# A change to a kernel

A Trainium2 kernel in raw Bass. Each change is traced through the code before it is run; then its result is given, and at the end why.

## The inputs

From the reference program:

~~~python
kernel_name = 'mk_gnn_preln_d2_gnn_r8_2e2e8d'
~~~

The reference program's inputs, by name, type and shape:

~~~text
x: float32 [6250, 160]
src: int32 [200000]
dst: int32 [200000]
edge_attr_3: float32 [200000, 3]
edge_attr_4: float32 [200000, 4]
edge_attr_64: float32 [200000, 64]
node_vec1: float32 [6250, 1]
L0_gnn_W_skip0: float32 [64, 96]
L0_gnn_W_skip1: float32 [32, 32]
L0_gnn_W_nl0: float32 [64, 64]
L0_gnn_W_nl1: float32 [32, 32]
L0_gnn_W_fc1: float32 [64, 64]
L0_gnn_W_fc2: float32 [64, 224]
L0_gnn_W_out_s: float32 [96, 96]
L0_gnn_W_out_v: float32 [128, 32]
L1_gnn_lin1_ws: float32 [64, 64]
L1_gnn_lin1_wv: float32 [32, 32]
L1_gnn_fc_w1: float32 [64, 64]
L1_gnn_fc_w2: float32 [64, 224]
L1_gnn_sc_ws: float32 [64, 96]
L1_gnn_sc_wv: float32 [32, 32]
L1_gnn_lin2_ws: float32 [96, 96]
L1_gnn_lin2_wv: float32 [128, 32]
~~~

## The kernel

This version passes the check below. Parts that the changes do not touch are left out, as marked.

~~~python
import numpy as np
import concourse.bass as bass
from concourse import mybir
from contextlib import ExitStack
FP32 = mybir.dt.float32
INT32 = mybir.dt.int32
ALU = mybir.AluOpType
ACT = mybir.ActivationFunctionType
AX = mybir.AxisListType
P = 125
NODES = 6250
EDGES = 200000
S_CH, V_CH = 64, 32
CH = S_CH + 3 * V_CH
# ... lines 15 to 17 left out
G = 8
GROUPS = EDGES // (P * G)
HID = 64
WCOLS = 224
MSG = 96 + 3 * 128
# ... lines 23 to 28 stand in the diff
LANES = 128
WINDOW = 128
ZERO_PARTS = 6
ZERO_COLS = ACC_ROWS // P * OUT // ZERO_PARTS
MAPS = CH + OUT
# ... lines 34 to 36 left out
def bc(ap, axis, n):
    ap = ap.unsqueeze(axis)
    shape = list(ap.shape)
    shape[axis] = n
    return ap.to_broadcast(shape)
def due(n, least=1):
    return not isinstance(n, int) or n >= least
def loop(engine, first, end, body, peel=1):
    for i in range(first, first + peel):
        body(i)
    with engine.Fori(first + peel, end) as i:
        body(i)
def exists(i):
    return not isinstance(i, int) or i >= 0
class Phase:
    pass
def allocate(nc, ctx):
    k = Phase()
    def sb(name, shape, dt=FP32):
        return ctx.enter_context(nc.sbuf_tensor(name, shape, dt))
# ... lines 57 to 63 stand in the diff
    k.iota_row = sb("iota_row", [128, WINDOW])
    k.base = sb("base", [128, GROUPS])
    k.base_i = sb("base_i", [128, GROUPS], INT32)
    k.near_i = sb("near_i", [128, GROUPS], INT32)
    k.near_rows = sb("near_rows", [128, GROUPS])
    k.moved = sb("moved", [128, GROUPS])
    k.narrow = sb("narrow", [128, 1], INT32)
# ... lines 71 to 78 left out
    k.banks = [ctx.enter_context(nc.psum_tensor(f"bank{n}", [128, BANK], FP32)) for n in range(8)]
    k.table = [nc.dram_tensor(f"table{l}", [NODES, CH], FP32).ap() for l in (0, 1)]
    k.x1 = nc.dram_tensor("x1", [P, NT * CH], FP32).ap()
    k.spans = nc.dram_tensor("spans", [GROUPS // 2, 4], FP32).ap()
    k.rhat = nc.dram_tensor("rhat", [P, GROUPS * G * 3], FP32).ap()
    k.acc = [[nc.dram_tensor(f"acc{l}_{n}", [ACC_ROWS, OUT], FP32).ap() for n in range(ACCS)]
# ... lines 85 to 89 left out
def zero_past_nodes(engine, k, layer):
    rows = k.acc[layer][0][NODES:ACC_ROWS, :].rearrange("(p t) c -> p (t c)", p=P)
    engine.dma_start(rows, k.zero[:, 0:2 * OUT]).then_inc(k.zeroed[layer], 16)
ZEROINGS = (ACCS - 1) * ZERO_PARTS + 1
def setup_phase(nc, k, w, ea3, attr, dst_col):
    ctx = ExitStack()
    with ctx:
        def sb(name, shape, dt=FP32):
            return ctx.enter_context(nc.sbuf_tensor(name, shape, dt))
        def sem(name):
            return ctx.enter_context(nc.semaphore(name))
# ... lines 101 to 107 left out
        HALF = GROUPS // 2
        dst = sb("dst", [P, GROUPS, G], INT32)
        ends_p = sb("ends_p", [P, 4, HALF])
        ends = sb("ends", [HALF, 4])
        ends_row = sb("ends_row", [128, HALF, 4])
        span = sb("span", [128, GROUPS])
        widest = sb("widest", [128, 1])
        step = sb("step", [128, GROUPS])
        least_step = sb("least_step", [128, 1])
        fits = sb("fits", [128, 1])
        iota_ri = sb("iota_ri", [128, WINDOW], INT32)
        iota_pi = sb("iota_pi", [128, 1], INT32)
        iota_p = sb("iota_p", [128, 1])
        s_cleared, s_weights, s_attr = sem("cleared"), sem("weights"), sem("attr")
        s_ea = [sem(f"ea_in{c}") for c in range(CHUNKS)]
        s_sum, s_norm, s_step, s_unit, s_stored = (
            sem("sum_sq"), sem("norm"), sem("dve_step"), sem("unit"), sem("rhat_stored"))
        s_filled, s_mask = sem("filled"), sem("masks")
        s_dst, s_ends_p, s_ends_ps, s_ends, s_spans, s_row, s_last = (
            sem("dst_in"), sem("ends_p"), sem("ends_psum"), sem("ends"), sem("spans_out"), sem("ends_row"),
            sem("last"))
        block = ctx.enter_context(nc.Block())
        @block.sync
        def _(sp):
            sp.dma_start(dst[:, :, :].rearrange("p g j -> p (g j)"), dst_col).then_inc(s_dst, 16)
            for c in range(CHUNKS):
                sp.dma_start(ea[:, c, :], ea3[:, c * EC * 3:(c + 1) * EC * 3]).then_inc(s_ea[c], 16)
            sp.dma_start(k.attr_c[:, :], attr).then_inc(s_attr, 16)
            sp.wait_ge(s_cleared, 1)
            n = 0
            for l in (0, 1):
                a, b, fc1, fc2 = k.maps_a[l], k.maps_b[l], k.fc1[l], k.fc2[l]
                t0 = 128 + 96
                for to, of in (
                    (a[0:64, 0:64], w[l]["lin_s"]), (a[0:64, 128:224], w[l]["skip_s"]),
                    (a[64:96, 64:96], w[l]["lin_v"]), (a[96:128, 96:128], w[l]["lin_v"]),
# ... lines 144 to 153 left out
                ):
                    sp.dma_start(to, of).then_inc(s_weights, 16)
                    n += 1
                for half in (0, 64):
                    for to, of, size in ((W_SS, 0, 64), (W_SV, 64, 64), (W_VV, 128, 32),
                                         (W_DOT, 160, 32), (W_CROSS, 192, 32)):
                        sp.dma_start(fc2[half:half + 64, to:to + size],
                                     w[l]["fc2"][:, of:of + size]).then_inc(s_weights, 16)
                        n += 1
            sp.wait_ge(s_ends, 4)
            sp.dma_start(k.spans, ends[:, :]).then_inc(s_spans, 16)
            sp.wait_ge(s_spans, 16)
            sp.dma_start(ends_row[:, :, :].rearrange("p g e -> p (g e)"),
                         k.spans.rearrange("(o g) e -> o (g e)", o=1).to_broadcast([128, 2 * GROUPS])
                         ).then_inc(s_row, 16)
            for c in range(CHUNKS):
                sp.wait_ge(s_unit, c + 1)
                sp.dma_start(k.rhat[:, c * EC * 3:(c + 1) * EC * 3], ea[:, c, :]).then_inc(s_stored, 16)
            sp.wait_ge(s_stored, 16 * CHUNKS)
            sp.wait_ge(s_weights, 16 * n)
            sp.wait_ge(s_attr, 16)
        n_weights = 2 * (16 + 10)
        @block.gpsimd
        def _(pool):
            pool.iota(k.trash_i[:, :], pattern=[[0, 1]], base=NODES, channel_multiplier=1).then_inc(s_mask, 1)
# ... lines 179 to 190 stand in the diff
            for c in range(CHUNKS):
                act.wait_ge(s_sum, c + 1)
                if c:
# ... lines 194 to 196 left out
        def _(pe):
            pe.wait_ge(s_mask, 5)
            pe.wait_ge(s_ends_p, 4)
            for c in range(4):
                nc.tensor.transpose(k.banks[c][0:HALF, 0:P], ends_p[:, c, :], k.ident[0:P, 0:P]).then_inc(s_ends_ps, 1)
        @block.vector
        def _(dve):
            nc.vector.memset(k.zero[:, :], 0.0)
            dve.wait_ge(s_dst, 16)
            for c in range(4):
                lo = HALF * (c % 2)
                nc.vector.tensor_reduce(ends_p[:, c, :], dst[:, lo:lo + HALF, :], AX.X,
                                        ALU.min if c < 2 else ALU.max).then_inc(s_ends_p, 1)
            for l in (0, 1):
                for weights in (k.maps_a[l], k.maps_b[l], k.fc1[l], k.map_q[l], k.map_yz[l]):
                    last = nc.vector.memset(weights[:, :], 0.0)
            last.then_inc(s_cleared, 1)
            steps = 0
            for c in range(CHUNKS):
                v = ea[:, c, :].rearrange("p (e i) -> p e i", i=3)
                dve.wait_ge(s_ea[c], 16)
                nc.vector.tensor_tensor(sq[:, :], ea[:, c, :], ea[:, c, :], ALU.mult).then_inc(s_step, 1)
                dve.wait_ge(s_step, 2 * c + 1)
                nc.vector.tensor_reduce(ss[:, :], sq[:, :].rearrange("p (e i) -> p e i", i=3), AX.X,
                                        ALU.add).then_inc(s_sum, 1)
                dve.wait_ge(s_norm, c + 1)
                nc.vector.reciprocal(inv[:, :], nrm[:, :]).then_inc(s_step, 1)
                dve.wait_ge(s_step, 2 * c + 2)
# ... lines 225 to 230 stand in the diff
                dve.wait_ge(s_ends_ps, c + 1)
                nc.vector.tensor_reduce(ends[:, c:c + 1], k.banks[c][0:HALF, 0:P], AX.X,
                                        ALU.min if c < 2 else ALU.max).then_inc(s_ends, 1)
            dve.wait_ge(s_row, 16)
            dve.wait_ge(s_last, 1)
            by_half = ends_row[:, :, :].rearrange("p g e -> p e g")
            least, greatest = by_half[:, 0:2, :], by_half[:, 2:4, :]
            def halves(x):
                return x[:, :].rearrange("p (h g) -> p h g", h=2)
            nc.vector.tensor_copy(halves(k.base), least)
            nc.vector.tensor_copy(halves(k.base_i), least)
            nc.vector.tensor_scalar(halves(k.near_i), least, float(NODES - WINDOW), None, ALU.min)
            nc.vector.tensor_scalar(halves(k.near_rows), least, float(NODES - WINDOW), iota_p[:, 0:1],
                                    ALU.min, ALU.add)
            nc.vector.tensor_tensor(halves(span), greatest, least, ALU.subtract).then_inc(s_last, 1)
            dve.wait_ge(s_last, 2)
            nc.vector.tensor_tensor(step[:, 1:GROUPS], k.base[:, 1:GROUPS], k.base[:, 0:GROUPS - 1],
                                    ALU.subtract)
            nc.vector.tensor_copy(step[:, 0:1], k.base[:, 0:1])
            nc.vector.tensor_reduce(widest[:, :], span[:, :], AX.X, ALU.max).then_inc(s_last, 1)
            dve.wait_ge(s_last, 3)
            nc.vector.tensor_scalar(k.moved[:, :], step[:, :], -1.0, iota_p[:, 0:1], ALU.mult, ALU.add)
            nc.vector.tensor_reduce(least_step[:, :], step[:, :], AX.X, ALU.min)
            nc.vector.tensor_scalar(fits[:, :], widest[:, :], float(WINDOW), None, ALU.is_lt).then_inc(s_last, 1)
            dve.wait_ge(s_last, 4)
            nc.vector.scalar_tensor_tensor(k.narrow[:, :], least_step[:, :], 0.0, fits[:, :], ALU.is_ge, ALU.mult)
            dve.wait_ge(s_weights, 16 * n_weights)
# ... lines 258 to 277 left out
def node_phase(nc, k, phase, x_in, x_out):
    combine, project = phase > 0, phase < 2
    ctx = ExitStack()
    with ctx:
        def sb(name, shape, dt=FP32):
            return ctx.enter_context(nc.sbuf_tensor(f"nodes{phase}_{name}", shape, dt))
        def sem(name):
            return ctx.enter_context(nc.semaphore(f"n{phase}_{name}"))
# ... lines 286 to 305 left out
        if project:
            std_ready, table_stored, skip_stored = sem("std_ready"), sem("table_stored"), sem("skip_stored")
            transposed, hT_ready, mapped, maps_ready = (
                sem("transposed"), sem("hT_ready"), sem("mapped"), sem("maps_ready"))
        last = phase - 1
# ... lines 311 to 329 left out
        def _(sp):
            def program(copies):
                def load(n, b):
                    sp.dma_start(x[b][:, :, :].rearrange("p t c -> p (t c)"),
                                 x_in[:, bass.ds(n * (NB * CH), NB * CH)]).then_inc(in_dma[b], 16)
                    for a in range(copies):
                        sums = k.acc[last][a][0:NODES, :].rearrange("(p t) c -> p (t c)", p=P)
# ... lines 337 to 352 left out
        def _(dve):
            def program(copies):
                def both(i):
                    for b in (0, 1):
# ... lines 357 to 359 left out
                        if combine:
# ... lines 361 to 377 left out
                            for c in range(3):
                                lo = S_CH + V_CH * c
                                ins = nc.vector.tensor_tensor(
# ... lines 381 to 415 left out
        def _(act):
# ... lines 417 to 425 left out
            def maps_out(n):
# ... lines 427 to 430 left out
                for t in range(NB):
# ... lines 432 to 435 left out
                    if phase == 1:
                        by_node = k.attr_c[:, bass.ds(n * NB + t, 1)]
                        nc.scalar.activation(maps[:, t, 0:128], bank[0:P, 0:128], ACT.Copy, scale=by_node)
                        nc.scalar.activation(maps[:, t, 128:CH], bank[0:P, MAPS_A:MAPS_A + V_CH], ACT.Copy,
                                             scale=by_node)
# ... lines 441 to 479 left out
        if project:
            @block.tensor
            def _(pe):
                def step(n):
# ... lines 484 to 486 left out
                    for t in range(NB):
# ... lines 488 to 490 left out
                        ins = nc.tensor.transpose(k.banks[bank][0:V_CH, col:col + P], h[:, t, 128:CH],
                                                  k.ident[0:P, 0:P])
                    ins.then_inc(transposed, 1)
# ... lines 494 to 496 left out
                    for t in range(NB):
                        bank = k.banks[3 + t]
                        nc.tensor.matmul(bank[0:P, 0:MAPS_A], hT_a[:, t, :], maps_a[:, :], start=True, stop=True)
                        nc.tensor.matmul(bank[0:P, MAPS_A:MAPS], hT_b[:, t, :], maps_b[:, :], start=True,
                                         stop=True).then_inc(mapped, 1)
                loop(pe, 0, STEPS, step)
def edge_phase(nc, k, layer, ef, idx, idx_rows, keycol, keys, vec, e0=None):
    ctx = ExitStack()
    with ctx:
        def sb(name, shape, dt=FP32):
            return ctx.enter_context(nc.sbuf_tensor(f"e{layer}_{name}", shape, dt))
        def two(name, shape, dt=FP32):
            return [sb(f"{name}{b}", shape, dt) for b in (0, 1)]
        def sem(name):
            return ctx.enter_context(nc.semaphore(f"e{layer}_{name}"))
        def sems(name, n=2):
            return [sem(f"{name}{m}") for m in range(n)]
        ef_in = two("ef", [128, 4 * P])
        idx_in = two("idx", [LANES, G], INT32)
        key_in = two("key", [P, G], INT32)
        keyrow = two("keyrow", [P, G, P], INT32)
        vec_in = two("vec", [P, G, 3])
        hid = two("hid", [128, 4 * P])
        wts = two("wts", [P, G, WCOLS])
        xg = two("xg", [LANES, G, CH])
        msg = two("msg", [P, G, MSG])
        same_in = two("same", [P, G, WINDOW])
        slot = two("slot", [LANES, G], INT32)
        outs = two("outs", [LANES, G, OUT])
        if layer == 1:
            e0_all = sb("e0_all", [P, GROUPS * G])
        qs = two("q", [P, G, S_CH])
        y = sb("y", [P, G, 3, V_CH])
# ... lines 530 to 540 stand in the diff
        by_e = sb("by_e", [P, G, 3, V_CH])
        if layer == 0:
            hot = two("hot", [WINDOW, G * P])
            xw = two("xw", [WINDOW, CH])
            row_of = two("row_of", [WINDOW, G * P], INT32)
        fc1, fc2 = k.fc1[layer], k.fc2[layer]
        out_s, out_v = k.out_s[layer], k.out_v[layer]
        same = [x[:, :, :].rearrange("p g e -> p (g e)")[:, 0:G * P].rearrange("p (g e) -> p g e", e=P)
                for x in same_in]
        agg_sb = two("agg_sb", [128, MSG])
        winT = two("winT", [128, 4, WINDOW])
        win_outs = two("win_outs", [WINDOW, OUT])
        moved_in = two("moved_in", [WINDOW, WINDOW])
        relative = sb("relative", [P, G])
        hid_ps = k.banks[0]
        w_ps, turned_ps, mapped_ps, sums_ps, x_ps = k.banks[1:3], k.banks[3:5], k.banks[5], k.banks[6], k.banks[7]
        agg_ps = k.banks[3:5]
        win_T_ps, win_out_ps = k.banks[5], k.banks[6]
        indexed, features, loaded, gathered = sems("indexed"), sems("features"), sems("loaded"), sems("gathered")
        keyed = sems("keyed")
# ... lines 561 to 567 stand in the diff
        if layer == 0:
            hot_ready = sem("hot_ready")
            x_psum, x_ready = sem("x_psum"), sem("x_ready")
            rows_in, window_in = sems("rows_in"), sems("window_in")
        added = [sems(f"added{b}_", G) for b in (0, 1)]
        passed, went_on, lanes_set = sem("passed"), sem("went_on"), sem("lanes_set")
        win_added = [added[0][0], added[1][0]]
        win_agg = [added[0][1], added[1][1]]
        moved_ready = added[0][2]
        summed = [added[0][3], added[1][3]]
        q_ready, spread = slotted, finished
        if layer == 1:
            e0_in = sem("e0_in")
        level, side_level = sem("level"), sem("side_level")
        LAST = GROUPS // 2 - 1
# ... lines 583 to 591 left out
        def pair(i, b, q):
            return i * 8 + (4 * b + q)
        def rounds(i, b, r):
            return (i * 2 + b) * len(X_ROUNDS) + r
        def before(i, b):
            return (i, 0) if b else (i - 1, 1)
        @block.sync
        def _(sp):
            def program(x_window, windowed):
                def load_early(i, b):
                    g = i * 2 + b
                    if not x_window:
                        if due(i):
                            sp.wait_ge(gathered[b], i * (16 * G))
                        sp.dma_start(idx_in[b][0:P, :], idx[:, bass.ds(g * G, G)]).then_inc(indexed[b], 16)
                    if due(i):
                        sp.wait_ge(hid_psum[b], i)
                    sp.dma_start(ef_in[b][:, :], ef[bass.ds(g * 128, 128), :]).then_inc(features[b], 16)
                def load_vectors(i, b):
                    g = i * 2 + b
                    if windowed:
                        if due(i):
                            sp.wait_ge(messages[b], i)
                        sp.dma_start(key_in[b][:, :], keycol[:, bass.ds(g * G, G)]).then_inc(keyed[b], 16)
                        if due(i):
                            sp.wait_ge(spread, i * 2 + (b - 1))
# ... lines 618 to 624 stand in the diff
                    g, b = i * 2 + (b - 1), 1 - b
# ... lines 626 to 632 stand in the diff
                    if due(i):
                        sp.wait_ge(hot_ready, i * 2 + (b - 1))
                    sp.dma_start(row_of[b][:, :],
                                 idx_rows[bass.ds(i * 2 + b, 1), :].to_broadcast([WINDOW, G * P])
                                 ).then_inc(rows_in[b], 16)
                def load_window(i, b):
                    if due(i):
                        sp.wait_ge(x_psum, (i * 2 + (b - 1)) * len(X_ROUNDS))
                        sp.sem_inc(went_on, 1)
                    first = sp.value_load(k.near_i[0:1, bass.ds(i * 2 + b, 1)], min_val=0, max_val=NODES - WINDOW)
                    sp.dma_start(xw[b][:, :], k.table[layer][bass.ds(first, WINDOW), :]).then_inc(window_in[b], 16)
                def store_window(i, b):
                    sp.wait_ge(sums_ready, i * 2 + (b + 1))
# ... lines 646 to 651 left out
                    first = sp.value_load(k.base_i[0:1, bass.ds(i * 2 + b, 1)], min_val=0, max_val=NODES - 1)
# ... lines 653 to 684 left out
                if windowed:
# ... lines 686 to 688 left out
                    for b in (0, 1):
                        sp.wait_ge(win_added[b], (LAST + 1) * 16)
# ... lines 691 to 694 left out
        def _(pool):
            def program(x_window, windowed):
# ... lines 697 to 700 left out
                def before_gathers(i, b):
                    pool.wait_ge(indexed[b], (i + 1) * 16)
                    if due(i):
                        pool.wait_ge(messages[b], i)
                    pool.sem_inc(passed, 1)
                def scatter(i, b, j):
                    if isinstance(i, int) and i + b + j == 0:
# ... lines 708 to 715 stand in the diff
                        pool.wait_ge(added[0][j + G - ACCS], (i + 1) * 16)
                    else:
                        if due(i):
                            pool.wait_ge(added[1][j + G - ACCS], i * 16)
                    pool.sem_inc(passed, 1)
                    pool.indirect_dma_start(k.acc[layer][j % ACCS],
                                            bass.IndirectOffsetOnAxis(ap=slot[b][:, j:j + 1], axis=0),
                                            outs[b][:, j, :], None, compute_op=ALU.add).then_inc(added[b][j], 16)
# ... lines 724 to 748 left out
                for b in (0, 1):
                    for j in range(G):
                        pool.wait_ge(added[b][j], (LAST + 1) * 16)
            choose(pool, program)
        @block.tensor
        def _(pe):
            def program(x_window, windowed):
# ... lines 756 to 761 left out
                def weights(i, b, q):
# ... lines 763 to 767 left out
                    for j in (0, 1):
                        cols = (2 * (q % 2) + j) * P
                        ins = nc.tensor.matmul(w_ps[q % 2][0:P, j * WCOLS:(j + 1) * WCOLS],
                                               hid[b][half:half + 64, cols:cols + P], fc2[half:half + 64, :],
                                               start=True, stop=True)
                    ins.then_inc(w_psum[q % 2], 1)
                def spread_x(i, b, r):
# ... lines 775 to 779 left out
                    for m, j in enumerate(X_ROUNDS[r]):
                        ins = nc.tensor.matmul(x_ps[0:P, m * CH:(m + 1) * CH], hot[b][:, j * P:(j + 1) * P],
                                               xw[b][:, :], start=True, stop=True)
                    ins.then_inc(x_psum, 1)
                def turn(i, b, q):
                    if q == 0:
                        pe.wait_ge(messages[b], i + 1)
                    if due(i) or b or q:
                        pe.wait_ge(turned_ready, pair(i, b, q) * 2)
                    for j in (0, 1):
                        for c, (lo, size) in enumerate(((0, 96), (96, 128), (224, 128))):
                            ins = nc.tensor.transpose(turned_ps[j][0:size, c * P:(c + 1) * P],
                                                      msg[b][:, 2 * q + j, lo:lo + size], k.ident[0:P, 0:P])
                        ins.then_inc(turned_psum, 1)
                def map_pair(i, b, q):
                    pe.wait_ge(turned_ready, pair(i, b, q) * 2 + 2)
                    if due(i) or b or q:
                        pe.wait_ge(mapped_ready, pair(i, b, q))
                    for j in (0, 1):
# ... lines 799 to 802 left out
                        ins = nc.tensor.matmul(to[:, 160:224], turned[j][:, 2, :], k.map_yz[layer][:, :],
                                               start=True, stop=True)
                    ins.then_inc(mapped_psum, 1)
                def sum_pair(i, b, q):
                    if q == 0:
                        pe.wait_ge(finished, i * 2 + (b + 1))
# ... lines 809 to 816 stand in the diff
                    if j == 0:
                        pe.wait_ge(messages[b], i + 1)
                        pe.wait_ge(spread, i * 2 + (b + 1))
                        if due(i):
                            pe.wait_ge(win_agg[b], i)
                    ins = nc.tensor.matmul(agg_ps[b][:, 0:MSG], same_in[b][:, j, :], msg[b][:, j, :],
                                           start=j == 0, stop=j == G - 1)
                    if j == G - 1:
                        ins.then_inc(summed[b], 1)
                def transposes(i, b):
                    pe.wait_ge(win_agg[b], i + 1)
                    if due(i) or b:
                        pe.wait_ge(turned_ready, i * 2 + b)
                    for c in range(4):
                        lo = 0 if c == 0 else 96 + 128 * (c - 1)
                        ins = nc.tensor.transpose(win_T_ps[:, c * WINDOW:(c + 1) * WINDOW],
                                                  agg_sb[b][:, lo:lo + 128], k.ident[:, :])
                    ins.then_inc(turned_psum, 1)
                def map_window(i, b):
                    pe.wait_ge(turned_ready, i * 2 + (b + 1))
                    if due(i) or b:
                        pe.wait_ge(sums_ready, i * 2 + b)
# ... lines 839 to 845 left out
                    for c in range(3):
                        lo = 96 + V_CH * c
                        ins = nc.tensor.matmul(win_out_ps[:, lo:lo + V_CH], winT[b][:, 1 + c, :], out_v[:, :],
                                               start=False, stop=c == 2)
                    ins.then_inc(sums_psum, 1)
                def windows(i, b, next_weights):
                    last = before(i, b)
# ... lines 853 to 860 left out
                def pairs(i, b, next_hidden, next_weights):
                    one = before(i, b)
                    two = before(*one)
                    for q in range(4):
                        last = (i, b, q - 1) if q else (*one, 3)
# ... lines 866 to 882 left out
                def slot(i, b, ahead_too=True):
# ... lines 884 to 909 left out
        def _(act):
            def program(x_window, windowed):
                def hidden(i, b):
# ... lines 913 to 915 left out
                    else:
                        nc.scalar.activation(hid[b][:, :], hid_ps[:, 0:4 * P], ACT.Silu,
                                             scale=HID ** -0.5).then_inc(hid_ready[b], 1)
                def weights(i, b, q):
# ... lines 920 to 925 left out
                    if layer == 1:
                        for j in (0, 1):
                            nc.scalar.activation(to[:, j, 0:W_SV], of[:, j, 0:W_SV], ACT.Copy,
                                                 scale=e0_all[:, bass.ds((i * 2 + b) * G + (2 * q + j), 1)])
                        to, of = to[:, :, W_SV:WCOLS], of[:, :, W_SV:WCOLS]
                    nc.scalar.activation(to, of, ACT.Copy).then_inc(w_ready[q % 2], 1)
                def spread_q(i, b, tiles):
                    if 0 in tiles:
                        act.wait_ge(q_ready, i * 2 + (b + 1))
                    for j in tiles:
                        for c in range(3):
                            lo = 96 + 128 * c
                            ins = nc.scalar.activation(msg[b][:, j, lo:lo + S_CH], qs[b][:, j, :], ACT.Copy,
                                                       scale=vec_in[b][:, j, c:c + 1])
                    if G - 1 in tiles:
                        ins.then_inc(spread, 1)
                def x_out(i, b, r):
                    tiles = X_ROUNDS[r]
                    act.wait_ge(x_psum, rounds(i, b, r) + 1)
                    nc.scalar.activation(xg[b][0:P, tiles[0]:tiles[-1] + 1, :].rearrange("p j c -> p (j c)"),
                                         x_ps[0:P, 0:len(tiles) * CH], ACT.Copy).then_inc(x_ready, 1)
                def turned_out(i, b, q):
                    if due(i) or b or q:
                        act.wait_ge(mapped_psum, pair(i, b, q))
                    for j in (0, 1):
                        act.wait_ge(turned_psum, pair(i, b, q) * 2 + (j + 1))
                        nc.scalar.activation(turned[j][0:96, 0, :], turned_ps[j][0:96, 0:P], ACT.Copy)
                        nc.scalar.activation(turned[j][:, 1:3, :].rearrange("c m e -> c (m e)"),
                                             turned_ps[j][:, P:3 * P], ACT.Copy).then_inc(turned_ready, 1)
                def mapped_out(i, b, q):
                    if due(i):
                        act.wait_ge(sums_psum, pair(i - 1, b, q) + 1)
                    act.wait_ge(mapped_psum, pair(i, b, q) + 1)
                    nc.scalar.activation(
                        mapped[b][:, 2 * q:2 * q + 2, 0:224],
                        mapped_ps[0:P, :].rearrange("p (j c) -> p j c", j=2)[:, :, 0:224],
                        ACT.Copy).then_inc(mapped_ready, 1)
                def sums_out(i, b, q):
                    if due(i):
                        act.wait_ge(added[b][2 * q], i * 16)
# ... lines 966 to 973 stand in the diff
                        nc.scalar.activation(agg_sb[b][:, :], agg_ps[b][:, 0:MSG], ACT.Copy).then_inc(win_agg[b], 1)
                    def transposed_out():
                        act.wait_ge(turned_psum, i * 2 + (b + 1))
                        nc.scalar.activation(winT[b][:, :, :].rearrange("c m e -> c (m e)"), win_T_ps[:, :],
                                             ACT.Copy).then_inc(turned_ready, 1)
                    def rows_out():
                        act.wait_ge(sums_psum, i * 2 + (b + 1))
                        if due(i):
                            act.wait_ge(win_added[b], i * 16)
                        nc.scalar.activation(win_outs[b][:, :], win_out_ps[:, 0:OUT],
                                             ACT.Copy).then_inc(sums_ready, 1)
                    return window_out, transposed_out, rows_out
                def windows(i, b, next_weights, next_spread=True):
                    last = before(i, b)
# ... lines 988 to 995 left out
                def pairs(i, b, next_hidden, next_weights):
                    one = before(i, b)
                    two = before(*one)
                    for q in range(4):
                        last = (i, b, q - 1) if q else (*one, 3)
# ... lines 1001 to 1025 left out
                def slot(i, b, ahead_too=True):
# ... lines 1027 to 1052 left out
        def _(dve):
            def program(x_window, windowed):
                tt = nc.vector.tensor_tensor
                def hot_of(i, b):
# ... lines 1057 to 1059 left out
                    nc.vector.tensor_scalar(hot[b][:, :], row_of[b][:, :],
                                            k.near_rows[:, bass.ds(i * 2 + b, 1)], None,
                                            ALU.is_equal).then_inc(hot_ready, 1)
                def moved_of(i, b):
                    if due(i):
                        dve.wait_ge(sums_psum, i * 2 + (b - 1))
                    nc.vector.tensor_scalar(moved_in[b][:, :], k.iota_row[:, :],
                                            k.moved[:, bass.ds(i * 2 + b, 1)], None,
                                            ALU.is_equal).then_inc(moved_ready, 1)
                def products(i, b, last):
                    n = i * 2 + b
                    def reached(l):
                        dve.wait_ge(level, n * 3 + l)
# ... lines 1073 to 1085 left out
                    if windowed:
# ... lines 1087 to 1091 left out
                        tt(qs[b][:, :, :], W[:, :, W_SV:W_DOT], X[:, :, 0:S_CH], ALU.mult).then_inc(q_ready, 1)
# ... lines 1093 to 1099 left out
                    tt(MV[:, :, :, 0:32], V, bc(W[:, :, W_VV:W_SV], 2, 3), ALU.mult).then_inc(level, 1)
                    if x_window and not last:
                        hot_of(i + 1, b)
                    reached(1)
                    tt(cross[:, :, 2:5:2, :], bc(y[:, :, 0, :], 2, 2), bc(e[:, :, 1:3], 3, V_CH), ALU.mult)
                    tt(cross[:, :, 1:4:2, :], bc(y[:, :, 2, :], 2, 2), bc(e[:, :, 0:2], 3, V_CH), ALU.mult)
                    tt(cross[:, :, 0, :], y[:, :, 1, :], bc(e[:, :, 2], 2, V_CH), ALU.mult)
                    tt(cross[:, :, 5, :], y[:, :, 1, :], bc(e[:, :, 0], 2, V_CH), ALU.mult)
                    ins = tt(dd[:, :, :], d[:, :, 0, :], d[:, :, 1, :], ALU.add)
                    ins.then_inc(level, 1)
                    if windowed:
                        tt(same_in[b][:, :, :], bc(k.iota_row[0:P, :], 1, G), bc(relative[:, :], 2, WINDOW),
                           ALU.is_equal)
                    reached(2)
                    tt(dd[:, :, :], dd[:, :, :], d[:, :, 2, :], ALU.add).then_inc(level, 1)
                    tt(MV[:, :, :, 32:64], cross[:, :, 0:3, :], cross[:, :, 3:6, :], ALU.subtract)
# ... lines 1116 to 1154 stand in the diff
                        if windowed:
                            if exists(before(i, b)[0]):
                                moved_of(*before(i, b))
                            continue
# ... lines 1159 to 1171 stand in the diff
                if x_window:
                    hot_of(0, 0)
                    hot_of(0, 1)
                loop(dve, 0, LAST, both, peel=2)
                both(LAST, last=True)
                if windowed:
# ... lines 1178 to 1185 stand in the diff
        "lin_v": "L0_gnn_W_nl1", "fc1": "L0_gnn_W_fc1", "fc2": "L0_gnn_W_fc2",
        "out_s": "L0_gnn_W_out_s", "out_v": "L0_gnn_W_out_v"},
    1: {"skip_s": "L1_gnn_sc_ws", "skip_v": "L1_gnn_sc_wv", "lin_s": "L1_gnn_lin1_ws",
# ... lines 1189 to 1191 left out
def build(nc, t, out):
    ctx = ExitStack()
    with ctx:
        k = allocate(nc, ctx)
        w = {l: {name: t[full] for name, full in _WEIGHTS[l].items()} for l in (0, 1)}
        setup_phase(nc, k, w, t["ea3"], t["attr"], t["dst_col"])
# ... lines 1198 to 1235 left out
~~~

## The check

Each version is built for the chip and then run in the instruction-level simulator with its race detector on. The run must end, and the outputs must be finite and agree with the reference within bounds. A version can fail by a data race, a semaphore race, a deadlock, NaN or inf, wrong values, a read of memory that it has not written, or a refusal by the build. The simulator fills memory that was never written with NaN and refuses most reads of bytes that still belong to an earlier tile.

## Change 1, to the kernel above

~~~diff
--- before.py
+++ after.py
@@ -23,6 +23,7 @@
 OUT = 96 + 3 * V_CH
 FEATS = 352
 ROW = 256
+SUMS = 2 * 97
 X_ROUNDS = ((0, 1, 2), (3, 4, 5), (6, 7))
 ACCS = 4
 ACC_ROWS = NODES + 2 * P
@@ -57,7 +58,8 @@
     k.zero = sb("zero", [P, ZERO_COLS])
     k.zeroed = [ctx.enter_context(nc.semaphore(f"zeroed{l}")) for l in (0, 1)]
     k.ident = sb("ident", [128, 128])
-    k.earlier = sb("earlier", [P, P])
+    k.falling = sb("falling", [P, 1])
+    k.limit = sb("limit", [P, 1])
     k.trash_i = sb("trash_i", [LANES, 1], INT32)
     k.trash = sb("trash", [LANES, 1])
     k.attr_c = sb("attr_c", [P, NT])
@@ -179,12 +181,11 @@
             pool.iota(iota_ri[:, :], pattern=[[1, WINDOW]], base=0, channel_multiplier=0).then_inc(s_mask, 1)
             pool.iota(iota_pi[:, :], pattern=[[0, 1]], base=0, channel_multiplier=1).then_inc(s_mask, 1)
             pool.memset(k.ident[:, :], 0.0).then_inc(s_filled, 1)
-            pool.memset(k.earlier[:, :], 1.0).then_inc(s_filled, 1)
-            pool.wait_ge(s_filled, 2)
+            pool.iota(k.falling[:, :].bitcast(INT32), pattern=[[0, 1]], base=(127 + 62) << 23,
+                      channel_multiplier=-(1 << 23)).then_inc(s_mask, 1)
+            pool.wait_ge(s_filled, 1)
             pool.affine_select(out=k.ident[:, :], in_=k.ident[:, :], compare_op=ALU.not_equal, fill=1.0,
                                base=0, pattern=[[-1, 128]], channel_multiplier=1).then_inc(s_mask, 1)
-            pool.affine_select(out=k.earlier[:, :], in_=k.earlier[:, :], compare_op=ALU.is_gt, fill=0.0,
-                               base=0, pattern=[[-1, P]], channel_multiplier=1).then_inc(s_mask, 1)
             pool.wait_ge(s_mask, 5)
         @block.scalar
         def _(act):
@@ -225,6 +226,7 @@
                 nc.vector.tensor_tensor(v, v, bc(inv[:, :], 2, 3), ALU.mult).then_inc(s_unit, 1)
             dve.wait_ge(s_mask, 5)
             nc.vector.tensor_copy(k.trash[:, :], k.trash_i[:, :])
+            nc.vector.tensor_scalar(k.limit[:, :], k.falling[:, :], 2.5, None, ALU.mult)
             nc.vector.tensor_copy(k.iota_row[:, :], iota_ri[:, :])
             nc.vector.tensor_copy(iota_p[:, :], iota_pi[:, :]).then_inc(s_last, 1)
             for c in range(4):
@@ -530,11 +532,9 @@
         d = sb("d", [P, G, 3, V_CH])
         dd = sb("dd", [P, G, V_CH])
         cross = sb("cross", [P, G, 6, V_CH])
-        masked = sb("masked", [P, G, P])
-        count = sb("count", [P, G])
-        away = sb("away", [P, G])
+        mass = two("mass", [P, G])
+        away = two("away", [P, G])
         move = sb("move", [P, G])
-        target = sb("target", [P, G], INT32)
         turned = two("turned", [128, 3, P])
         mapped = two("mapped", [P, G, ROW])
         kept = two("kept", [P, G, 3])
@@ -561,7 +561,7 @@
         hid_psum, hid_ready = sems("hid_psum"), sems("hid_ready")
         messages = sems("messages")
         w_psum, w_ready = sems("w_psum"), sems("w_ready")
-        slotted, finished = sem("slotted"), sem("finished")
+        slotted, finished, keys_used, kept_move = sem("slotted"), sem("finished"), sem("keys_used"), sem("kept_move")
         turned_psum, turned_ready = sem("turned_psum"), sem("turned_ready")
         mapped_psum, mapped_ready = sem("mapped_psum"), sem("mapped_ready")
         sums_psum, sums_ready = sem("sums_psum"), sem("sums_ready")
@@ -618,7 +618,7 @@
                     else:
                         first = isinstance(i, int) and (i, b) == (1, 0)
                         if due(i):
-                            sp.wait_ge(slotted, 1 if first else i * 2 + (b - 2))
+                            sp.wait_ge(keys_used, 1 if first else i * 2 + (b - 2))
                     sp.dma_start(vec_in[b][:, :, :].rearrange("p g a -> p (g a)"),
                                  vec[:, bass.ds(g * (G * 3), G * 3)]).then_inc(loaded[b], 16)
                 def load_keys(i, b):
@@ -626,7 +626,7 @@
                     col = keycol[:, bass.ds(g * G, G)]
                     row = keys[bass.ds(g, 1), :].to_broadcast([P, G * P])
                     if due(g, 2):
-                        sp.wait_ge(slotted, g - 1)
+                        sp.wait_ge(keys_used, g - 1)
                     sp.dma_start(keyrow[b][:, :, :].rearrange("p g e -> p (g e)"), row).then_inc(keyed[b], 16)
                     sp.dma_start(key_in[b][:, :], col).then_inc(keyed[b], 16)
                 def load_rows(i, b):
@@ -708,8 +708,8 @@
                         if layer == 0:
                             pool.wait_ge(k.zeroed[0], 16 * ZEROINGS)
                         pool.wait_ge(lanes_set, 1)
-                    if j % 2 == 0:
-                        pool.wait_ge(sums_ready, pair(i, b, j // 2) + 1)
+                    if j == 0:
+                        pool.wait_ge(slotted, i * 2 + (b + 1))
                     if j >= ACCS:
                         pool.wait_ge(added[b][j - ACCS], (i + 1) * 16)
                     elif b:
@@ -809,8 +809,8 @@
                     if due(i) or b or q:
                         pe.wait_ge(sums_ready, pair(i, b, q))
                     for j in (0, 1):
-                        row = mapped[b][:, 2 * q + j, :].rearrange("p (h c) -> p h c", h=2)[:, :, 0:96]
-                        ins = nc.tensor.matmul(sums_ps[0:P, j * OUT:(j + 1) * OUT], same[b][:, 2 * q + j, :],
+                        row = mapped[b][:, 2 * q + j, :].rearrange("p (h c) -> p h c", h=2)[:, :, 0:97]
+                        ins = nc.tensor.matmul(sums_ps[0:P, j * SUMS:(j + 1) * SUMS], same[b][:, 2 * q + j, :],
                                                row, start=True, stop=True)
                     ins.then_inc(sums_psum, 1)
                 def agg_window(i, b, j):
@@ -966,8 +966,10 @@
                     if due(i):
                         act.wait_ge(added[b][2 * q + 1], i * 16)
                     act.wait_ge(sums_psum, pair(i, b, q) + 1)
-                    nc.scalar.activation(outs[b][0:P, 2 * q:2 * q + 2, :].rearrange("p j c -> p (j c)"),
-                                         sums_ps[0:P, 0:2 * OUT], ACT.Copy).then_inc(sums_ready, 1)
+                    sums = sums_ps[0:P, 0:2 * SUMS].rearrange("p (j h c) -> p j h c", j=2, h=2)
+                    nc.scalar.activation(mass[b][:, 2 * q:2 * q + 2], sums[:, :, 1, 96], ACT.Copy)
+                    nc.scalar.activation(outs[b][0:P, 2 * q:2 * q + 2, :].rearrange("p j (h c) -> p j h c", h=2),
+                                         sums[:, :, :, 0:96], ACT.Copy).then_inc(sums_ready, 1)
                 def window_steps(i, b):
                     def window_out():
                         act.wait_ge(summed[b], i + 1)
@@ -1116,39 +1118,29 @@
                     reached(3)
                     tt(M[:, :, 64:96], dd[:, :, :], W[:, :, W_DOT:W_CROSS], ALU.mult).then_inc(messages[b], 1)
                 def finish(i, b):
-                    for j in range(G):
-                        if due(i):
-                            dve.wait_ge(added[b][j], i * 16)
-                    dve.wait_ge(slotted, i * 2 + (b + 1))
-                    nc.vector.tensor_copy(slot[b][0:P, :], target[:, :])
                     dve.wait_ge(mapped_ready, pair(i, b, 4))
                     part = mapped[b][:, :, 96:128]
                     vectors = mapped[b][:, :, 128:224].rearrange("p g (c m) -> p g c m", c=3)
                     tt(by_e[:, :, :, :], bc(part, 2, 3), bc(kept[b][:, :, :], 3, V_CH),
                        ALU.mult).then_inc(side_level, 1)
-                    dve.wait_ge(side_level, (i * 2 + b) * 4 + 4)
+                    dve.wait_ge(side_level, i * 2 + (b + 1))
                     tt(vectors, vectors, by_e[:, :, :, :], ALU.add).then_inc(finished, 1)
-                def rows_to_add(i, b):
-                    n = i * 2 + b
-                    def reached(l):
-                        dve.wait_ge(side_level, n * 4 + l)
-                    S, keys_c = same[b], key_in[b][:, :]
+                def same_keys(i, b):
+                    keys_c = key_in[b][:, :]
                     dve.wait_ge(keyed[b], (i + 1) * 32)
                     if due(i):
                         dve.wait_ge(sums_psum, pair(i - 1, b, 4))
-                    tt(S[:, :, :], keyrow[b][:, :, :], bc(keys_c, 2, P), ALU.is_equal).then_inc(side_level, 1)
-                    reached(1)
-                    for j in range(G):
-                        nc.vector.tensor_tensor_reduce(
-                            out=masked[:, j, :], in0=S[:, j, :], in1=k.earlier[:, :], scale=1.0,
-                            scalar=0.0, op0=ALU.mult, op1=ALU.add, accum_out=count[:, j:j + 1])
-                    nc.vector.tensor_scalar(away[:, :], keys_c, -1.0, k.trash[0:P, 0:1],
-                                            ALU.mult, ALU.add).then_inc(side_level, 1)
-                    reached(2)
-                    nc.vector.scalar_tensor_tensor(move[:, :], count[:, :], 1.0, away[:, :],
-                                                   ALU.min, ALU.mult).then_inc(side_level, 1)
-                    reached(3)
-                    tt(target[:, :], move[:, :], keys_c, ALU.add).then_inc(slotted, 1)
+                    tt(same[b][:, :, :], keyrow[b][:, :, :], bc(keys_c, 2, P), ALU.is_equal)
+                    nc.vector.tensor_scalar(away[b][:, :], keys_c, -1.0, k.trash[0:P, 0:1],
+                                            ALU.mult, ALU.add).then_inc(keys_used, 1)
+                def slots(i, b):
+                    dve.wait_ge(sums_ready, pair(i, b, 4))
+                    dve.wait_ge(keys_used, i * 2 + (b + 1))
+                    nc.vector.scalar_tensor_tensor(move[:, :], mass[b][:, :], k.limit[:, 0:1], away[b][:, :],
+                                                   ALU.is_lt, ALU.mult).then_inc(kept_move, 1)
+                    dve.wait_ge(kept_move, i * 2 + (b + 1))
+                    nc.vector.tensor_scalar(slot[b][0:P, :], move[:, :], -1.0, k.trash[0:P, 0:1],
+                                            ALU.mult, ALU.add).then_inc(slotted, 1)
                 def both(i, last=False):
                     for b in (0, 1):
                         products(i, b, last)
@@ -1159,13 +1151,18 @@
                         if exists(i - 1):
                             finish(i - 1, b)
                         nc.vector.tensor_copy(kept[b][:, :, :], vec_in[b][:, :, :])
-                        if exists(before(i, b)[0]):
-                            rows_to_add(*before(i, b))
+                        one = before(i, b)
+                        three = before(*before(*one))
+                        if exists(three[0]):
+                            slots(*three)
+                        if exists(one[0]):
+                            same_keys(*one)
                 for b in (0, 1):
                     if not x_window:
                         nc.vector.memset(idx_in[b][:, :], 0)
                     if not windowed:
                         nc.vector.memset(outs[b][:, :, :], 0.0)
+                        nc.vector.tensor_copy(mapped[b][:, :, 224:225], bc(k.falling[:, :], 1, G))
                         nc.vector.tensor_copy(slot[b][:, :], k.trash[:, :].to_broadcast([LANES, G]))
                 ins = nc.vector.memset(win_outs[1][:, :], 0.0)
                 ins.then_inc(lanes_set, 1)
@@ -1178,8 +1175,11 @@
                     moved_of(LAST, 1)
                 else:
                     finish(LAST, 0)
-                    rows_to_add(LAST, 1)
+                    slots(LAST - 1, 1)
+                    same_keys(LAST, 1)
                     finish(LAST, 1)
+                    slots(LAST, 0)
+                    slots(LAST, 1)
             choose(dve, program)
 _WEIGHTS = {
     0: {"skip_s": "L0_gnn_W_skip0", "skip_v": "L0_gnn_W_skip1", "lin_s": "L0_gnn_W_nl0",
~~~

### Trace

1. The diff, in order.
   - Constant `SUMS = 194`.
   - `k.earlier` becomes `k.falling` and `k.limit`, both [125,1].
   - Setup on Pool: a memset and an affine_select go, and an iota into `k.falling` arrives; `s_filled` and `s_mask` counts change.
   - Setup on DVE: `k.limit` is written.
   - Edge buffers: `masked`, `count` and `target` go; `mass` and `away` are now pairs.
   - New semaphores `keys_used` and `kept_move`.
   - Sync waits in `load_vectors` and `load_keys` move to `keys_used`.
   - `scatter` waits on `slotted` instead of `sums_ready`.
   - `sum_pair` takes 97 columns per half into bank 6.
   - `sums_out` has two activations, one into `mass`.
   - DVE: `finish` shrinks, `rows_to_add` splits into `same_keys` and `slots`, column 224 of `mapped` is set, and the tail changes.

2. Setup counts. `s_mask` gets increments from `trash_i`, `iota_ri`, `iota_pi`, `falling` and the ident select: 5, matching every `wait_ge(s_mask, 5)`. `s_filled` gets 1 from the ident memset, and the wait is 1. The select still follows its memset by that wait.

3. The value of `falling`. The base is 189<<23 = 1585446912, below 2^31. Partition p holds (189-p)<<23, which as fp32 is 2^(62-p). At p = 124 the exponent field is 65, so the value is 2^-62, a normal number. All values are multiples of 2^23, exact even if generated through fp32. DVE writes `k.limit` = 2.5·2^(62-p) after `s_mask` reaches 5. Iota on GpSimd into SBUF is legal by the Trainium skill's GPSIMD page.

4. Does the mass test reproduce the old count? For edge e, the sum over equal keys of 2^(62-e') is at most about 2·2^(62-e) when e is first, below 2.5. With any earlier equal edge it is at least 3·2^(62-e), above 2.5. The margins survive fp32 rounding. So `is_lt` gives 1 for the first edge. `move` is then trash-key, and `slot = -move + trash = key`; otherwise it is trash. The result equals the old target.

5. Matmul shapes. `mapped` rows of 256 split into halves of 128; 0:97 takes columns 0..96 and 128..224. Column 96 belongs to the 0:224 range that `mapped_out` writes, so it is initialised; its sum is dropped. Column 224 is written only by `tensor_copy(mapped[b][:, :, 224:225], bc(k.falling[:, :], 1, G))`, shapes [125,8,1] on both sides. `mapped_out` stops at 224, so it survives every trip. PE reads it only after `finished`, which a later DVE instruction raises after waiting on other engines. No NaN enters there.

6. Bank 6. Outputs occupy 0:194 and 194:388 of 512 fp32 columns. Both matmuls carry `start=True`, and the second clears the bank's written bits. The PSUM page of the Trainium skill says data is kept, and neither accumulates, so both sums stand.

7. `sums_out`. `sums` is [125,2,2,97]; `sums[:, :, 1, 96]` is [125,2], matching `mass[b][:, 2q:2q+2]`. The outs copy is [125,2,2,96] on both sides. The increment sits on the second activation, so PE's wait `pair(i,b,q)` covers both reads; ScalarE is strict FIFO.

8. Is `mass[b]` overwritten before DVE reads it? `sums_out` of group n+2 waits `added[b][2q]` and `[2q+1]` at i*16, i.e. the scatters of group n. Those follow `slotted` ≥ n+1, raised after `slots(n)` read the mass. Ordered.

9. `slot[b]` lost its eight `added` waits in `finish`. For group n+2, `slots` waits `sums_ready` ≥ pair(i,b,4), meaning all four `sums_out` ran, and those four waited for all eight `added` values. The scatter DMAs have finished reading, so the removed waits are replaced transitively.

10. `scatter` lost its `sums_ready` wait for `outs`. `slots` waits all four quarters, then raises `slotted`; Pool waits n+1 at j=0, and later j follow in queue order. Covered.

11. `away[b]`: DVE slot g runs `slots(g-3)` then `same_keys(g-1)`, with equal parity. `slots` waits on `kept_move`, so its read of `away` is complete before the rewrite. `keys_used` ≥ n+1 guards the read after write. `move` is read and rewritten in DVE order with further waits between.

12. Loop trips. GROUPS = 200, LAST = 99. At (0,1) `same_keys(0,0)`; at (1,0) three = (-1,1), skipped; at (1,1) `slots(0,0)`; at (2,0), the first symbolic trip, `slots(0,1)`. At (99,1) `slots(98,0)`. The tail does (98,1), (99,0), (99,1), so `slotted` reaches 200. `same_keys` covers 0..199, and `side_level` now rises once per `finish`, matching i*2+b+1.

13. Sync waits. `load_keys` g waits g-1, so `same_keys(g-2)` has read both key buffers; the `away` instruction is its last reader. `load_vectors` g waits g-2, so `same_keys(g-3)` ran, which in DVE slot g-2 stands after the copy to `kept`. For (1,0) the value is 1, raised in slot 1. The `keyed` threshold stays 32 per trip.

14. Can `slots` deadlock? `slots(n)` stands in DVE slot n+3, after `products(n+3)`. It needs `sums_out(n)`, which needs `finished` n+1 from DVE slot n+2, already issued. `sums_out(n)` needs scatter n-2, hence `slots(n-2)` in DVE slot n+1. No cycle among PE, ACT and DVE in the printed lines.

15. Pool order is the remaining question. `scatter(n,0)` now waits until after `products(n+3)`, which needs gather n+3. If the queue placed scatter n before any gather of n+3, this would lock. The interleaving stands in left-out lines 724 to 748. The printed `before_gathers` needs `indexed` of n+3 and `messages` of n+1 for group n+3, so gathers can run ahead of that scatter. No printed line shows a cycle.

16. Same-row overlap: `same[b]` is rewritten after `sums_psum` of group n. PE reads it after `finished`, and `same_keys(n)` in slot n+1 precedes `finish(n)` in slot n+2; in the tail `same_keys(99,1)` precedes `finish(99,1)`. SBUF use shrinks, since `masked` was 4000 bytes per partition.

17. Weighing. No fault is established. The riskiest new access is the rewrite of `slot[b]` without direct `added` waits, closed by `dve.wait_ge(sums_ready, pair(i, b, 4))` with the `added` waits in `sums_out`. A deadlock through the Pool queue is the residual risk. The forecast is that the version passes.

Verdict before the run: it passes the check (chance of passing: 66 in 100).

### Result

The version failed with a data race.

~~~text
RaceCondition: Single-core race (core 0)
WRITE(e0_move) without proper synchronization with prior op READ(e0_move) which is DVE instruction #4362, but this WRITE is only synchronized with DVE instructions through #4361.
Prior Instruction I-5956 : DVE TensorScalarPtr wait:S[e0_kept_move]>=199 out=[dt.int32@e0_slot0_set:[[8, 125], [1, 8]]] in=[dt.float32@e0_move_set:[[8, 125], [1, 8]], -1, dt.float32@trash_set:[[1, 125], [1, 1]]] op0=AluOpType.mult reverse0=False op1=AluOpType.add reverse1=False apply_transpose=False is_tensor_scalar_addr=False is_scalar_tensor_tensor=False is_tensor_tensor_scan=False negate_second_output=False  update:S[e0_slotted]++1
Current Instruction I-5959 : DVE TensorScalarPtr wait:S[e0_keys_used]>=200 out=[dt.float32@e0_move_set:[[8, 125], [1, 8]]] in=[dt.float32@e0_mass1_set:[[8, 125], [1, 8]], dt.float32@limit_set:[[1, 125], [1, 1]], dt.float32@e0_away1_set:[[8, 125], [1, 8]]] op0=AluOpType.is_lt reverse0=False op1=AluOpType.mult reverse1=False apply_transpose=False is_tensor_scalar_addr=False is_scalar_tensor_tensor=True is_tensor_tensor_scan=False negate_second_output=False  update:S[e0_kept_move]++1
~~~

## Trying a fix

The message, for layer 0, sets a read of `move` (instruction #4362, the `tensor_scalar` of `slots(LAST, 0)`, waiting `kept_move` >= 199) against the write of `move` in `slots(LAST, 1)`, waiting `keys_used` >= 200. The write is known to follow only #4361, the instruction whose `kept_move` increment makes 199. In the loop, waits in `products` part two calls of `slots`; in the tail, `finish(LAST, 1)` parts the first two. The last two calls are adjacent, and neither `sums_ready` nor `keys_used` follows that read, so step 11's "further waits between" fails there. The tail lines exposed it; `move` has one buffer while `mass` and `away` have two. The repair must wait for the previous group's `slotted` increment, raised by the reading instruction. Placed in `slots`, it serves every call.

~~~diff
--- before.py
+++ after.py
@@ -1136,4 +1136,6 @@
                 def slots(i, b):
                     dve.wait_ge(sums_ready, pair(i, b, 4))
+                    if due(i) or b:
+                        dve.wait_ge(slotted, i * 2 + b)
                     dve.wait_ge(keys_used, i * 2 + (b + 1))
                     nc.vector.scalar_tensor_tensor(move[:, :], mass[b][:, :], k.limit[:, 0:1], away[b][:, :],
~~~

Before `slots` of group n, exactly n increments of `slotted` have been issued by the same engine, the last by the instruction that read `move`. Waiting for n therefore orders the rewrite and cannot deadlock: for the last group the value is 199. Group 0 skips the wait. No buffer or semaphore is added. The remaining risk is a second fault hidden behind this one, in layer 1 or at the end; since layer 0 reached its last group, that weighs little. Chance of passing: 87 in 100.

The patched version stopped with an error in the simulator.

~~~text
RuntimeError: Attempt to wait on semaphore #121 n2_dve_done but uncleared and last updated by ends_row
~~~

### A second try, on top of the first

The run shows the first fault gone: the simulator now reaches `n2_dve_done`, in the last node phase, and a fault that the race hid appears. The message says that semaphore #121 was last raised as `ends_row` in the setup phase and never cleared before this wait. The change adds `keys_used` and `kept_move` in `edge_phase`, which serves two layers: four more allocations. Most likely the allocator hands out fresh numbers first, and those four pushed the last phase onto a used one. The aliases `win_added` and `q_ready` already save semaphores. The repair must return the count to its old value. The order of `same_keys` and `finish` is strictly alternating, so `side_level` can carry both: 2n+1 and 2n+2 for group n. `slotted` can likewise carry both instructions of `slots`: 2n+1 and 2n+2.

~~~diff
--- before.py
+++ after.py
@@ -562,5 +562,5 @@
         messages = sems("messages")
         w_psum, w_ready = sems("w_psum"), sems("w_ready")
-        slotted, finished, keys_used, kept_move = sem("slotted"), sem("finished"), sem("keys_used"), sem("kept_move")
+        slotted, finished = sem("slotted"), sem("finished")
         turned_psum, turned_ready = sem("turned_psum"), sem("turned_ready")
         mapped_psum, mapped_ready = sem("mapped_psum"), sem("mapped_ready")
@@ -619,5 +619,5 @@
                         first = isinstance(i, int) and (i, b) == (1, 0)
                         if due(i):
-                            sp.wait_ge(keys_used, 1 if first else i * 2 + (b - 2))
+                            sp.wait_ge(side_level, 1 if first else i * 4 + (2 * b - 5))
                     sp.dma_start(vec_in[b][:, :, :].rearrange("p g a -> p (g a)"),
                                  vec[:, bass.ds(g * (G * 3), G * 3)]).then_inc(loaded[b], 16)
@@ -627,5 +627,5 @@
                     row = keys[bass.ds(g, 1), :].to_broadcast([P, G * P])
                     if due(g, 2):
-                        sp.wait_ge(keys_used, g - 1)
+                        sp.wait_ge(side_level, g * 2 - 3)
                     sp.dma_start(keyrow[b][:, :, :].rearrange("p g e -> p (g e)"), row).then_inc(keyed[b], 16)
                     sp.dma_start(key_in[b][:, :], col).then_inc(keyed[b], 16)
@@ -710,5 +710,5 @@
                         pool.wait_ge(lanes_set, 1)
                     if j == 0:
-                        pool.wait_ge(slotted, i * 2 + (b + 1))
+                        pool.wait_ge(slotted, i * 4 + (2 * b + 2))
                     if j >= ACCS:
                         pool.wait_ge(added[b][j - ACCS], (i + 1) * 16)
@@ -1124,5 +1124,5 @@
                     tt(by_e[:, :, :, :], bc(part, 2, 3), bc(kept[b][:, :, :], 3, V_CH),
                        ALU.mult).then_inc(side_level, 1)
-                    dve.wait_ge(side_level, i * 2 + (b + 1))
+                    dve.wait_ge(side_level, i * 4 + (2 * b + 2))
                     tt(vectors, vectors, by_e[:, :, :, :], ALU.add).then_inc(finished, 1)
                 def same_keys(i, b):
@@ -1133,13 +1133,13 @@
                     tt(same[b][:, :, :], keyrow[b][:, :, :], bc(keys_c, 2, P), ALU.is_equal)
                     nc.vector.tensor_scalar(away[b][:, :], keys_c, -1.0, k.trash[0:P, 0:1],
-                                            ALU.mult, ALU.add).then_inc(keys_used, 1)
+                                            ALU.mult, ALU.add).then_inc(side_level, 1)
                 def slots(i, b):
                     dve.wait_ge(sums_ready, pair(i, b, 4))
                     if due(i) or b:
-                        dve.wait_ge(slotted, i * 2 + b)
-                    dve.wait_ge(keys_used, i * 2 + (b + 1))
+                        dve.wait_ge(slotted, i * 4 + 2 * b)
+                    dve.wait_ge(side_level, i * 4 + (2 * b + 1))
                     nc.vector.scalar_tensor_tensor(move[:, :], mass[b][:, :], k.limit[:, 0:1], away[b][:, :],
-                                                   ALU.is_lt, ALU.mult).then_inc(kept_move, 1)
-                    dve.wait_ge(kept_move, i * 2 + (b + 1))
+                                                   ALU.is_lt, ALU.mult).then_inc(slotted, 1)
+                    dve.wait_ge(slotted, i * 4 + (2 * b + 1))
                     nc.vector.tensor_scalar(slot[b][0:P, :], move[:, :], -1.0, k.trash[0:P, 0:1],
                                             ALU.mult, ALU.add).then_inc(slotted, 1)
~~~

Each edge phase again creates as many semaphores as before the change, so the last node phase should get the number it had. The counts close: `side_level` and `slotted` both end at 400, the tail keeps the alternation, and group 1's first vector load waits for 1. In `slots`, the wait for 2n parts one group's increments from the next. The risk is a left-out user of `slotted` or `side_level`, or a semaphore race on a shared count; both seem small. Chance of passing: 84 in 100.

The patched version passed the check.

The run confirms that neither message returns; the version was not run on a chip. The patch cures both faults. The `slotted` wait matters at the tail's last junction; elsewhere in the printed calls it is already covered. The allocator's order stands in no printed line, so the cause given for the second message is inferred; neither shared count was tested alone. The first try's "must" was too strict: by the printed waits, a pair of `move` buffers would also part the last two calls. That the semaphore count had to return to exactly its old value was not shown either. The last forecast's "group 1's first vector load" is wrong: with (i, b) = (1, 0) it is group 2.

## Why change 1 failed

The deciding rule comes from the first message: for the race detector, DVE program order alone does not order this write after the earlier read. The kernel before the change also had one `move`, but there `finish` waited for `slotted`, which the reader of `move` raised, and in the tail `finish(LAST, 0)` stood before `rows_to_add(LAST, 1)`. Besides, `rows_to_add` waited, before it wrote `move`, for its own `side_level` increments, which come after the earlier read. The change took the `slotted` wait out of `finish`, but putting it back there would not help: no `finish` stands between the last two calls of `slots`, and `slots` itself has no wait that covers the earlier read.

The second message gives another rule: the simulator refuses a wait on a semaphore that still carries an earlier owner's count. The new semaphores of an edge phase must therefore be weighed against those that later phases need.

Harm from the first fault on a chip is unclear and not run. The Trainium skill's VectorE page reports stale same-engine reads after writes, which is a different order from a write after a read.

The trace in hindsight. Step 11 failed: "`move` is read and rewritten in DVE order with further waits between." It did not check which waits stand there, or whether they cover the reader. Step 12 listed the order at the tail, (98,1), (99,0), (99,1), without testing `move` in it. Reading the leading waits of `slots` for groups 198 and 199 would have shown that nothing proves the `tensor_scalar` finished.

Step 1 listed the two new semaphores, but no step weighed their number over two edge phases and the node phase after them. Of the resources, step 16 weighed only SBUF space.

Step 17 named `slot[b]` the riskiest access; its transitive cover in step 9 holds. The Pool deadlock of step 15 did not appear when the patched version ran. Step 1 was also wrong in a detail: the `s_mask` total stays 5, as step 2 counts it, and only the `s_filled` total changes.

To carry over. Wherever a single scratch buffer is rewritten, in the loop, where the loop meets the tail, or between two calls in the tail, check for a wait that proves the last reader done, not merely the last writer. Queue order on DVE alone does not satisfy the race detector; a wait that counts an increment of the reader, or of a later DVE compute instruction, does. Count new semaphores over all phases as well, since a later phase can be given one that still holds an old count.
